# A change to a kernel

A Trainium2 kernel in raw Bass. Each change is traced through the code before it is run; then its result is given, and at the end why.

## The inputs

From the reference program:

~~~python
kernel_name = 'mk_conv_seq_d2_conv_nchw384_r2_5b8438'
~~~

The reference program's inputs, by name, type and shape:

~~~text
x: float32 [16, 192, 56, 56]
L0_conv_pw_w: float32 [192, 192]
L0_conv_pw_g: float32 [192]
L0_conv_pw_b: float32 [192]
L0_conv_pw_m: float32 [192]
L0_conv_pw_v: float32 [192]
L0_conv_dwk_w: float32 [192, 1, 13, 13]
L0_conv_dwk_g: float32 [192]
L0_conv_dwk_b: float32 [192]
L0_conv_dwk_m: float32 [192]
L0_conv_dwk_v: float32 [192]
L0_conv_dw1_w: float32 [192]
L0_conv_dw1_g: float32 [192]
L0_conv_dw1_b: float32 [192]
L0_conv_dw1_m: float32 [192]
L0_conv_dw1_v: float32 [192]
L1_conv_ln1_g: float32 [192]
L1_conv_ln1_b: float32 [192]
L1_conv_ln2_g: float32 [192]
L1_conv_ln2_b: float32 [192]
L1_conv_gamma1: float32 [192]
L1_conv_gamma2: float32 [192]
L1_conv_att_alpha: float32 [4]
L1_conv_att_w1: float32 [192, 1, 1, 1]
L1_conv_att_w3: float32 [192, 1, 3, 3]
L1_conv_att_w5: float32 [192, 1, 5, 5]
L1_conv_att_wk: float32 [192, 192]
L1_conv_att_wv: float32 [192, 192]
L1_conv_att_wr: float32 [192, 192]
L1_conv_att_wo: float32 [192, 192]
L1_conv_sp_decay: float32 [2, 192]
L1_conv_sp_first: float32 [2, 192]
L1_conv_ffn_alpha: float32 [4]
L1_conv_ffn_w1: float32 [192, 1, 1, 1]
L1_conv_ffn_w3: float32 [192, 1, 3, 3]
L1_conv_ffn_w5: float32 [192, 1, 5, 5]
L1_conv_ffn_wk: float32 [768, 192]
L1_conv_ffn_wv: float32 [192, 768]
L1_conv_ffn_wr: float32 [192, 192]
~~~

## The kernel

This version passes the check below. Parts that the changes do not touch are left out, as marked.

~~~python
from contextlib import ExitStack
import concourse.bass as bass
from concourse import mybir
F32 = mybir.dt.float32
F32R = mybir.dt.float32r
ALU = mybir.AluOpType
ACT = mybir.ActivationFunctionType
AX_X = mybir.AxisListType.X
C = 192
W = 56
HW = W * W
CT = 96
KT = C // CT
HID = 4 * C
HT = HID // 128
G = 8
NG = C // G
PJ = W // 2
K13, K5, K3 = 13, 5, 3
PITCH = 62
PXC = 2 * W
PXP = PITCH + W
JC = 4
NCH = PJ // JC
TC = JC * PXC
# ... lines 26 to 44 left out
def free(ap, pattern, offset=0):
    return bass.AP(ap.tensor, ap.offset + offset, [list(ap.ap[0])] + pattern)
def dram(t, offset, pattern):
    return bass.AP(t.tensor, offset, pattern)
def taps_view(ap, k, centre):
    return free(ap, [[PITCH, k], [1, k]], centre - (k // 2) * (PITCH + 1))
def rounded(ap):
    return ap.bitcast(F32R)
def split_matmul(pe, bank, w, x, start, stop):
    (w_hi, w_lo), (x_hi, x_lo) = ([rounded(p) for p in t] for t in (w, x))
    pe.matmul(bank, w_hi, x_hi, start=start, stop=False)
    pe.matmul(bank, w_hi, x_lo, start=False, stop=False)
    return pe.matmul(bank, w_lo, x_hi, start=False, stop=stop)
class Mem:
    def __init__(self, nc, ctx):
        self.nc, self.ctx = nc, ctx
    def sb(self, name, shape, dt=F32):
        return self.ctx.enter_context(self.nc.sbuf_tensor(name, shape, dt))
    def ps(self, name, shape=(128, 512)):
        return self.ctx.enter_context(self.nc.psum_tensor(name, list(shape), F32))
    def sem(self, name):
        return self.ctx.enter_context(self.nc.semaphore(name))
def pair_batch(t, B, b, offset=None):
    row = B * G * PJ
    return dram(t, b * G * PJ if offset is None else offset, [[row, PXC], [PXC * row, NG], [1, G * PJ]])
# ... lines 70 to 72 left out
def copy_pairs(eng, to, of, signal):
    for r in range(2):
        tile, rest = slice(r * PITCH, r * PITCH + W), r * W
        part = []
        for ap in (to, of):
            dims = [list(d) for d in ap.ap]
            if dims[0][1] == PXP:
                part.append(ap[tile])
            else:
                part.append(bass.AP(ap.tensor, ap.offset + rest * dims[0][0], [[dims[0][0], W]] + dims[1:]))
        eng.dma_start(part[0], part[1]).then_inc(signal, 16)
def by_group(t):
    return t[:, :, :].rearrange("p (g c) j -> p g (c j)", g=NG)
def prepare(nc, ins, keep, wpw, shift_pw, f13_d, f5a_d, f5f_d, sa_d, sf_d, bias_d):
    with ExitStack() as ctx:
# ... lines 88 to 95 left out
        _, c13, l13, _ = band(K13)
        _, c5, l5, _ = band(K5)
# ... lines 98 to 115 left out
        stored = m.sem("prep_stored")
# ... lines 117 to 220 left out
def pointwise(nc, B, x, wpw, shift_pw, xpw_d):
    with ExitStack() as ctx:
# ... lines 223 to 225 left out
        NB = 7
        ps = [m.ps(f"pw_ps{i}") for i in range(NB)]
# ... lines 228 to 230 left out
        stored = [m.sem(f"xpw_stored{u}") for u in range(2)]
# ... lines 232 to 245 left out
        def _(pe):
            with pe.Fori(0, B // 2) as i:
                for u in range(2):
                    pe.wait_ge(loaded[u], i * 16 + 16)
                    for jp in range(PAIRS):
                        pe.wait_ge(ps_free, i * (2 * PAIRS) + (u * PAIRS + jp + 1))
                        bank = ps[jp % NB]
                        for q in range(2):
                            j = 2 * jp + q
                            for k in range(KT):
                                mm = pe.matmul(bank[0:PXC, q * C:(q + 1) * C],
# ... lines 257 to 283 left out
def depthwise(nc, B, name, src, parts, k, f_d, dst, bias_d, stats, flipped=False):
# ... lines 285 to 287 left out
    with ExitStack() as ctx:
# ... lines 289 to 300 left out
        ps = [m.ps(f"{name}_ps{i}") for i in range(G)]
        zeroed = m.sem(f"{name}_bands_zeroed")
        w_loaded = [m.sem(f"{name}_band_loaded{u}") for u in range(2)]
# ... lines 304 to 306 left out
        stored = [m.sem(f"{name}_stored{u}") for u in range(2)]
        out_read = m.sem(f"{name}_output_summed")
        sq = m.sb(f"{name}_squares", [PXP, B, G, PJ])
        part = [m.sb(f"{name}_part{n}", [PXP, B, PJ]) for n in range(2)]
# ... lines 311 to 327 left out
        def _(sp):
            def place(g):
                return [g * (PXC * B * G * PJ), g * G, g * (G * length)]
            def load_input(at, u):
                whole = raw[u][:, :, :, :].rearrange("p b c j -> p (b c j)")
# ... lines 333 to 361 left out
        def _(pe):
            pe.sem_inc(conv_done, BASE)
            with pe.Fori(0, NG // 2) as i:
                for n in range(2 * G):
# ... lines 366 to 370 left out
                    for d in order:
                        lo, hi = max(0, -d), min(PJ, PJ - d)
                        at = 2 * PITCH * (dmax - d if flipped else dmax + d)
                        mm = split_matmul(pe, ps[cc][0:PXP, lo * B:hi * B],
# ... lines 375 to 389 left out
        def _(dve):
# ... lines 391 to 398 left out
            by_pixel = lambda t: t[:, :, :, :].rearrange("p b c j -> p b j c")
            with dve.Fori(0, NG // 2) as i:
                for u in range(2):
                    dve.wait_ge(ps_free, i * (2 * G) + (G * (u + 2)))
                    dve.wait_ge(summed, i * 4 + (2 * u + 2))
                    dve.tensor_reduce(part[0][:, :, :], by_pixel(out[u]), AX_X, ALU.add).then_inc(reduced, 1)
                    dve.wait_ge(reduced, i * 4 + (2 * u + 1))
                    dve.tensor_add(s1[:, :], s1[:, :], flat(part[0])).then_inc(summed, 1)
                    dve.tensor_mul(sq[:, :, :, :], out[u][:, :, :, :], out[u][:, :, :, :]).then_inc(out_read, 1)
                    dve.wait_ge(out_read, i * 2 + (u + 3))
                    dve.tensor_reduce(part[1][:, :, :], by_pixel(sq), AX_X, ALU.add).then_inc(reduced, 1)
                    dve.wait_ge(reduced, i * 4 + (2 * u + 2))
                    dve.tensor_add(s2[:, :], s2[:, :], flat(part[1])).then_inc(summed, 1)
        @block.scalar
        def _(act):
            act.sem_inc(ps_free, G)
            for u in range(2):
                act.sem_inc(stored[u], 32)
            def round_parts(i, n):
                u, cc, number, loads = channel(i, n)
                act.wait_ge(conv_done, i * (2 * G) + (n + 1 + BASE - SLOTS))
                if cc == 0:
                    act.wait_ge(w_loaded[u], loads * 32)
# ... lines 422 to 426 left out
            def groups(i, last):
                for n in range(2 * G):
# ... lines 429 to 431 left out
                    if cc == 0:
                        act.wait_ge(stored[u], i * 32 + 32)
# ... lines 434 to 448 left out
            for u in range(2):
                act.wait_ge(stored[u], 32 * (NG // 2 + 1))
def omni(nc, B, name, src, f_d, s_d, dst, rs, ms):
    dmax, _, length, cols = band(K5)
    N = B * PJ
    assert N <= 512
    with ExitStack() as ctx:
# ... lines 456 to 463 left out
        NB = 4
        ps = [m.ps(f"{name}_ps{i}") for i in range(NB)]
# ... lines 466 to 469 left out
        w_loaded = [m.sem(f"{name}_band_loaded{u}") for u in range(2)]
# ... lines 471 to 479 left out
        stored = [m.sem(f"{name}_stored{u}") for u in range(2)]
        block = ctx.enter_context(nc.Block())
        H = G // 2
        BASE = 2 * G
        W_LOADS, IN_LOADS = 48, 32
# ... lines 485 to 489 left out
        def _(sp):
            def place(g):
                return [g * (PXC * B * G * PJ), g * (G * length), g * (G * cols)]
            def load_input(at, u):
                whole = raw[u][:, :, :, :].rearrange("p b c j -> p (b c j)")
                group = dram(src, at[0], [[B * G * PJ, PXC], [1, B * G * PJ]])
                copy_pairs(sp, whole, group, in_loaded[u])
            def load_bands(at, u):
                for r in range(2):
                    sp.dma_start(wt[u][r * PITCH:r * PITCH + W, :, :],
                                 dram(f_d, at[1] + PITCH * r, [[1, W], [length, G], [1, cols]])
                                 ).then_inc(w_loaded[u], 16)
                sp.dma_start(wt[u][W:W + 1, :, :], dram(s_d, at[2], [[G * cols, 1], [cols, G], [1, cols]])
                             ).then_inc(w_loaded[u], 16)
# ... lines 504 to 515 left out
        def _(pe):
            pe.sem_inc(conv_done, BASE)
            with pe.Fori(0, NG // 2) as i:
                for n in range(2 * G):
# ... lines 520 to 524 left out
                    for d in order:
                        lo, hi = max(0, -d), min(PJ, PJ - d)
                        at = 2 * PITCH * (dmax + d)
                        mm = split_matmul(pe, ps[n % NB][0:PXP, lo * B:hi * B],
# ... lines 529 to 531 left out
                    mm.then_inc(conv_done, 1)
# ... lines 533 to 542 left out
        def _(dve):
# ... lines 544 to 551 left out
            def scale(i, g, half):
                u, _, number, loads = channel(i, g * G)
                part = slice(half * H, (half + 1) * H)
# ... lines 555 to 559 left out
            def centre_(i, g, half):
                v = z[g % 2][:, half * H:(half + 1) * H].rearrange("p c j b -> p c (j b)")
                dve.wait_ge(scaled, i * 4 + (2 * g + half + 1))
                dve.tensor_sub(v, v, free(ms_ps, [[0, H], [1, N]])).then_inc(centred, 1)
# ... lines 564 to 582 left out
        def _(act):
            act.sem_inc(ps_free, NB)
            for u in range(2):
                act.sem_inc(stored[u], 32)
            def round_parts(i, n):
                u, cc, number, loads = channel(i, n)
                act.wait_ge(conv_done, i * (2 * G) + (n + 1 + BASE - SLOTS))
                if cc == 0:
                    act.wait_ge(w_loaded[u], loads * W_LOADS)
                act.activation(rounded(wp[n % SLOTS][0][:, :]), wt[u][:, cc, :], ACT.Copy).then_inc(band_high, 1)
# ... lines 593 to 595 left out
            def groups(i, last):
                for n in range(2 * G):
# ... lines 598 to 600 left out
                    if cc == 0:
                        act.wait_ge(stored[u], i * 32 + 32)
                    act.wait_ge(conv_done, i * (2 * G) + (BASE + n + 1))
                    act.activation(out[u][:, :, cc, :], ps[n % NB][0:PXP, 0:N].rearrange("p (j b) -> p b j", b=B),
                                   ACT.Copy).then_inc(ps_free, 1)
# ... lines 606 to 615 left out
            for u in range(2):
                act.wait_ge(stored[u], 32 * (NG // 2 + 1))
def norm_scales(nc, name, s1, s2, minus_one, s1_d=None, s2_d=None):
    with ExitStack() as ctx:
# ... lines 620 to 629 left out
        def _(sp):
            if s1_d is not None:
                sp.wait_ge(cleared, 2)
                copy_pairs(sp, s1[:, :], s1_d, loaded)
                copy_pairs(sp, s2[:, :], s2_d, loaded)
# ... lines 635 to 638 left out
        def _(dve):
            if s1_d is not None:
# ... lines 641 to 644 left out
            dve.wait_ge(step, 1)
            dve.tensor_mul(t[:, :], s1[:, :], s1[:, :]).then_inc(step, 1)
            dve.wait_ge(step, 2)
            dve.scalar_tensor_tensor(s2[:, :], s2[:, :], 1.0 / C, t[:, :], ALU.mult, ALU.subtract
                                     ).then_inc(step, 1)
            dve.wait_ge(step, 3)
            dve.tensor_scalar(s2[:, :], s2[:, :], 0.0, LN_EPS, ALU.max, ALU.add).then_inc(var_ready, 1)
            dve.wait_ge(root, 1)
            dve.reciprocal(s2[:, :], s2[:, :]).then_inc(step, 1)
            dve.wait_ge(step, 4)
            dve.tensor_mul(s1[:, :], s1[:, :], s2[:, :]).then_inc(step, 1)
        @block.scalar
        def _(act):
            act.wait_ge(var_ready, 1)
            act.activation(s2[:, :], s2[:, :], ACT.Sqrt).then_inc(root, 1)
# ... lines 660 to 665 stand in the diff
    with ExitStack() as ctx:
        m = Mem(nc, ctx)
        X = m.sb("mix_pairs", [PXP, C, PJ])
        Y = m.sb("residual_pairs", [PXC, C, PJ])
        xT = m.sb("mixT", [CT, KT, HW])
        kS = m.sb("k_all", [CT, KT, HW])
        vS = m.sb("v_all", [CT, KT, HW])
        rS = m.sb("r_all", [CT, KT, HW])
        att = m.sb("gated_wkv", [CT, KT, HW])
        s1 = m.sb("tok_sum", [PXC, PJ])
        s2 = m.sb("tok_square_sum", [PXC, PJ])
        junk = m.sb("tok_squares", [PXC, C])
        zu_ps = [m.ps(f"proj_ps{i}") for i in range(2)]
        o_ps = [m.ps(f"out_ps{i}") for i in range(2)]
        x_loaded = m.sem("mix_loaded")
        y_loaded = m.sem("residual_loaded")
        pads = m.sem("gaps_cleared")
        zt_ready = m.sem("mixT_in_psum")
# ... lines 684 to 692 left out
        stored = m.sem("tok_stored")
        O = [m.sb(f"run_max{u}", [CT, 1 + QT]) for u in range(RING)]
        AX = [m.sb(f"decay_exponent{u}", [CT, QT]) for u in range(2)]
        A = [m.ps(f"decay_factor{u}") for u in range(2)]
        E = [m.sb(f"input_factor{u}", [CT, QT]) for u in range(RING)]
        EV = [m.sb(f"input_times_v{u}", [CT, QT]) for u in range(2)]
        PQ = m.ps("sums_state", (128, 2, 512))
# ... lines 700 to 787 left out
        def _(sp):
            def load_x(b):
                copy_pairs(sp, by_group(X), pair_batch(mix_d, B, b), x_loaded)
            def load_y(b, offset=None):
                sp.dma_start(by_group(Y), pair_batch(y_d, B, b, offset)).then_inc(y_loaded, 16)
            def store(b, squares, stores):
                sp.wait_ge(sq_done, squares)
                sp.dma_start(pair_batch(tok_d, B, b), by_group(Y)).then_inc(stored, 16)
                for d, t in ((s1_d, s1), (s2_d, s2)):
                    sp.dma_start(dram(d, b * PJ, [[B * PJ, PXC], [1, PJ]]), t[:, :]).then_inc(stored, 16)
                sp.wait_ge(stored, stores)
# ... lines 799 to 801 left out
            sp.wait_ge(zt_ready, ZT)
            load_x(1)
            with sp.Fori(0, B - 2) as i:
                sp.wait_ge(zt_ready, i * ZT + 2 * ZT)
# ... lines 806 to 824 left out
        def _(pe):
# ... lines 826 to 834 left out
            def projected_bank_free(r, t, o):
                turned = r.ct == 0 and t + 1 < NCH
# ... lines 837 to 840 left out
            def turn(r, t):
                for ct in range(KT):
                    bank_free(r, t, ct)
                    for jj in range(JC):
                        tr = pe.transpose(turned_bank(t, ct)[0:CT, jj * PXP:(jj + 1) * PXP],
                                          X[:, ct * CT:(ct + 1) * CT, JC * t + jj], keep.ident[:, :])
                    tr.then_inc(zt_ready, 1)
            def project(r, t):
                if r.ct == 0:
                    pe.wait_ge(xT_ready, r.image(ZT, KT * (t + 1) + KT))
                for o in range(UC):
                    projected_bank_free(r, t, o)
                    for k in range(KT):
                        mm = pe.matmul(projected_bank(r.ct, t, o)[0:CT, 0:TC], keep.wkvr[:, k, o, r.ct * CT:(r.ct + 1) * CT],
                                       xT[:, k, t * TC:(t + 1) * TC], start=(k == 0), stop=(k == KT - 1))
                    mm.then_inc(un_ready, 1)
            def project_out(image, group):
                if group == 0:
                    pe.wait_ge(g_done, image.at(2, 3))
                for jp in (2 * group, 2 * group + 1):
                    pe.wait_ge(tok_done, image.at(PJ, 2 * jp + 1))
                    for q in range(2):
                        j = 2 * jp + q
                        for ct in range(KT):
                            mm = pe.matmul(o_ps[jp % 2][0:PXC, q * C:(q + 1) * C],
                                           att[:, ct, PXC * j:PXC * (j + 1)],
                                           keep.wo[:, ct, :], start=(ct == 0), stop=(ct == KT - 1))
                    mm.then_inc(out_ps_ready, 1)
            def step(i, m_, done=None):
# ... lines 870 to 872 left out
                if r.ct == 0:
                    pe.wait_ge(x_loaded, r.image(32, 32))
# ... lines 875 to 888 left out
        def _(act):
            act.sem_inc(xT_ready, KT)
            act.sem_inc(un_read, UC)
            act.sem_inc(sq_done, 1)
            for sem in (a_exp, e_exp, ln_done, rec_done):
                act.sem_inc(sem, NQ)
            def mix(r, t):
                if r.ct or t >= NCH:
                    return
                need(act, un_ready, r.at(UT, UC * (t + 1) - UT))
                for ct in range(KT):
                    act.wait_ge(zt_ready, r.image(ZT, KT * t + ct + 1))
                    act.activation(xT[:, ct, t * TC:(t + 1) * TC].rearrange("p (j r w) -> p j r w", j=JC, r=2),
                                   transposed(turned_bank(t, ct), reverse=True), ACT.Copy).then_inc(xT_ready, 1)
# ... lines 903 to 910 left out
            def receptance(r):
                act.wait_ge(un_read, r.at(UT, UT + UC))
                act.activation(rS[:, r.ct, :], rS[:, r.ct, :], ACT.Sigmoid).then_inc(sr_done, 1)
# ... lines 914 to 927 left out
            def column_k(unit):
# ... lines 929 to 933 left out
                act.activation(grid(E[unit.slot]), part_of(kS, unit), ACT.Copy).then_inc(kt_done, 1)
# ... lines 935 to 940 left out
            def step(i, m_, done=None):
                steps = stepped(i, m_)
                rows = any(unit.rows for unit in units_of(i, m_))
# ... lines 944 to 973 left out
        def _(pool):
            for sem in (wkv_done, e_arg, a_arg, ev_done):
                pool.sem_inc(sem, NQ)
            def exponents(unit):
# ... lines 978 to 981 left out
                pool.tensor_tensor(e[:, :], k, o[:, 1:1 + QT], ALU.subtract).then_inc(e_arg, 1)
# ... lines 983 to 1016 left out
        def _(dve):
            dve.memset(X[:, :, :], 0.0).then_inc(pads, 1)
            dve.sem_inc(tok_done, 3)
            dve.sem_inc(g_done, 1)
            for sem in (carry_done, o_done, p_done, q_done, n_done, d_done, kept):
                dve.sem_inc(sem, NQ)
            dve.tensor_copy(decay_ps, keep.decay[:, :, :].rearrange("p k n -> p (k n)")).then_inc(decay_kept, 1)
            dve.wait_ge(decay_kept, 1)
            def run_max(unit):
# ... lines 1026 to 1040 left out
                dve.tensor_tensor_scan(o[:, 1:1 + QT], free(unit.decay_ps, [[0, QT]]), k, start,
                                       ALU.add, ALU.max).then_inc(o_done, 1)
# ... lines 1043 to 1055 left out
            def outputs(unit):
                e, ev = E[unit.slot][:, :], EV[unit.slot % 2][:, :]
                dve.wait_ge(q_done, unit.count())
                dve.scalar_tensor_tensor(e, e, unit.bonus, Q, ALU.mult, ALU.add
                                         ).then_inc(d_done, 1)
                dve.wait_ge(p_done, unit.count())
                dve.scalar_tensor_tensor(ev, ev, unit.bonus, P, ALU.mult, ALU.add
# ... lines 1063 to 1070 left out
            def add_residual(image, group):
                if group == 0:
                    dve.wait_ge(y_loaded, image.at(16, 16))
                for j in range(JC * group, JC * (group + 1)):
# ... lines 1075 to 1077 left out
                    dve.scalar_tensor_tensor(Y[:, :, j], o_ps[(j // 2) % 2][0:PXC, q * C:(q + 1) * C], 1.0,
                                             Y[:, :, j], ALU.mult, ALU.add, accum_out=s1[:, j:j + 1]
                                             ).then_inc(tok_done, 1)
            def step(i, m_, done=None):
                steps = stepped(i, m_)
                if steps[0][1] is None:
                    for n in range(2):
                        run_max(steps[n][0])
                for unit, before, after, second in steps:
                    if unit.position == 1 and m_ > 1:
                        gate(Tile(i, m_ - 2))
                    sums(unit)
                    outputs(unit)
                    if second is not None:
                        run_max(second)
                    if done is not None and unit.position in RESIDUAL_AT:
                        add_residual(done, RESIDUAL_AT.index(unit.position))
            supersteps(dve, step)
            gate(Tile(B - 1, 1))
# ... lines 1097 to 1124 stand in the diff
        w_split = m.sem("ffn_weights_split")
        xh_ready = m.sem("ffn_mixT_high")
# ... lines 1127 to 1248 stand in the diff
                    for h in range(HT):
                        pool.wait_ge(kh_ready, i * (CH * HT) + (HT * n + h + 1))
                        pool.tensor_tensor(rounded(kk[n % 2][1][:, h, :]), whole[h % KW][:, :],
                                           kk[n % 2][0][:, h, :], ALU.subtract).then_inc(kl_ready, 1)
            with pool.Fori(0, B // 2 - 1) as i:
                images(i, False)
# ... lines 1255 to 1328 stand in the diff
        self.wkvr = m.sb("kvr_weights", [CT, KT, 3, C])
        self.wo = m.sb("attention_out_weights", [CT, KT, C])
        self.decay = m.sb("wkv_decay", [CT, KT, 2])
        self.bonus = m.sb("wkv_bonus", [CT, KT, 2])
def build(nc, B, ins, out, debug=None):
    scratch = lambda name, shape: (debug or {}).get(name) or nc.dram_tensor(name, shape, F32).ap()
    pair_shape = [NG, PXC, B, G * PJ]
    xpw_d = scratch("x_pointwise", pair_shape)
    y_d = scratch("y_gelu", pair_shape)
    mixa_d = scratch("att_mix", pair_shape)
    tok_d = scratch("tok", pair_shape)
    mixf_d = scratch("ffn_mix", pair_shape)
    f13_d = scratch("flat13", [C, band(K13)[2]])
    f5a_d = scratch("flat5_att", [C, band(K5)[2]])
    f5f_d = scratch("flat5_ffn", [C, band(K5)[2]])
# ... lines 1344 to 1346 left out
    s1_d = scratch("tok_sums", [PXC, B * PJ])
    s2_d = scratch("tok_square_sums", [PXC, B * PJ])
    with ExitStack() as ctx:
        m = Mem(nc, ctx)
        keep = Kept(m)
        with ExitStack() as inner:
            mi = Mem(nc, inner)
            wpw, shift_pw = mi.sb("pointwise_weights", [CT, KT, C]), mi.sb("pointwise_shift", [128, C])
            prepare(nc, ins, keep, wpw, shift_pw, f13_d, f5a_d, f5f_d, sa_d, sf_d, bias_d)
            pointwise(nc, B, ins["x"], wpw, shift_pw, xpw_d)
        with ExitStack() as inner:
            mi = Mem(nc, inner)
            s1, s2 = mi.sb("y_sum", [PXP, B * PJ]), mi.sb("y_square_sum", [PXP, B * PJ])
            depthwise(nc, B, "dw13", xpw_d, PXC, K13, f13_d, y_d, bias_d, (s1, s2), flipped=True)
            norm_scales(nc, "ln1", s1, s2, ins["minus_one"])
            omni(nc, B, "omni1", y_d, f5a_d, sa_d, mixa_d, s2, s1)
        attention(nc, B, keep, mixa_d, y_d, tok_d, s1_d, s2_d)
        with ExitStack() as inner:
            mi = Mem(nc, inner)
            s1, s2 = mi.sb("t_sum", [PXP, B * PJ]), mi.sb("t_square_sum", [PXP, B * PJ])
# ... lines 1367 to 1399 left out
def kernel(**inputs):
# ... lines 1401 to 1403 left out
    B = arrays["x"].shape[0]
    nc = bacc.Bacc("TRN2", target_bir_lowering=False, num_devices=1)
    ins = {n: nc.dram_tensor(n, a.shape, mybir.dt.from_np(a.dtype), kind="ExternalInput").ap()
# ... lines 1407 to 1410 left out
~~~

## The check

Each version is built for the chip and then run in the instruction-level simulator with its race detector on. The run must end, and the outputs must be finite and agree with the reference within bounds. A version can fail by a data race, a semaphore race, a deadlock, NaN or inf, wrong values, a read of memory that it has not written, or a refusal by the build. The simulator fills memory that was never written with NaN and refuses most reads of bytes that still belong to an earlier tile.

## Change 1, to the kernel above

~~~diff
--- before.py
+++ after.py
@@ -660,6 +660,8 @@
 def transposed(bank, reverse=False):
     s = -1 if reverse else 1
     return free(bank[0:CT, :], [[PXP, JC], [s * PITCH, 2], [s, W]], PXP - 1 if reverse else 0)
+def turned(bank, rows):
+    return free(bank[0:rows, :], [[PXC, JC], [-1, PXC]], PXC - 1)
 def by_pixel(ap):
     return ap.rearrange("p (j r w) -> p j r w", j=JC, r=2)
 def attention(nc, B, keep, mix_d, y_d, tok_d, s1_d, s2_d):
@@ -1097,28 +1099,35 @@
             for group in range(NCH):
                 add_residual(Image(B - 1), group)
 def feed_forward(nc, B, ins, keep, mix_d, tok_d, out):
+    C0, C1 = 128, C - 128
     with ExitStack() as ctx:
         m = Mem(nc, ctx)
-        X = [m.sb(f"ffn_mix{u}", [PXP, C, PJ]) for u in range(2)]
-        T = [m.sb(f"ffn_tok{u}", [PXP, C, PJ]) for u in range(2)]
-        wk = m.sb("ffn_wk", [CT, KT, HID])
+        X = [m.sb(f"ffn_mix{u}", [PXC, C, PJ]) for u in range(2)]
+        T = [m.sb(f"ffn_tok{u}", [PXC, C, PJ]) for u in range(2)]
+        wk = [m.sb(f"ffn_wk{n}", [128, HID]) for n in range(2)]
+        wr = [m.sb(f"ffn_wr{n}", [128, C]) for n in range(2)]
         wv = m.sb("ffn_wv", [128, HT, C])
-        wr = m.sb("ffn_wr", [CT, KT, C])
         gam = m.sb("gamma2", [128, C])
-        wk_parts = [m.sb(f"ffn_wk_part{n}", [CT, KT, HID]) for n in range(2)]
-        wv_parts = [m.sb(f"ffn_wv_part{n}", [128, HT, C]) for n in range(2)]
-        wr_parts = [m.sb(f"ffn_wr_part{n}", [CT, KT, C]) for n in range(2)]
-        xT = [[m.sb(f"ffn_mixT{u}_part{n}", [CT, KT, TC]) for n in range(2)] for u in range(2)]
+        wk_hi = [m.sb(f"ffn_wk{n}_high", [128, HID]) for n in range(2)]
+        wk_lo = [m.sb(f"ffn_wk{n}_rest", [(C0, C1)[n], HID]) for n in range(2)]
+        WIDE = C + C
+        wr_parts = [m.sb(f"ffn_wr{n}_parts", [128, WIDE]) for n in range(2)]
+        wv_parts = m.sb("ffn_wv_parts", [128, HT, WIDE])
+        HI, LO, HI_LO, HI1 = slice(0, C0), slice(2 * C1 + C0, WIDE), slice(C0, 2 * C1 + C0), slice(C0, C)
+        x0 = [[m.sb(f"ffn_mixT{u}_part{n}", [C0, TC]) for n in range(2)] for u in range(2)]
+        x1 = [m.sb(f"ffn_mixT{u}_end", [2 * C1, TC]) for u in range(2)]
         kk = [[m.sb(f"hidden{u}_part{n}", [128, HT, TC]) for n in range(2)] for u in range(2)]
         KW = 3
         whole = [m.sb(f"hidden_whole{u}", [128, TC]) for u in range(KW)]
-        sg = [m.sb(f"ffn_gate{u}", [CT, KT, TC]) for u in range(2)]
-        gv = m.sb("gated", [CT, KT, TC])
-        res = [m.sb(f"result{u}", [CT, KT, TC]) for u in range(2)]
-        z_ps = [m.ps(f"f_mixT_ps{i}") for i in range(KT)]
-        t_ps = [m.ps(f"f_tokT_ps{i}") for i in range(KT)]
+        sg = [[m.sb(f"ffn_gate{u}_{c}", [(C0, C1)[c], TC]) for c in range(2)] for u in range(2)]
+        gv = [m.sb(f"gated{c}", [(C0, C1)[c], TC]) for c in range(2)]
+        res = [[m.sb(f"result{u}_{c}", [(C0, C1)[c], TC]) for c in range(2)] for u in range(2)]
+        r_rest = m.sb("ffn_r_rest", [C1, TC])
+        v_rest = m.sb("ffn_out_rest", [C1, TC])
+        z_ps = [m.ps(f"f_mixT_ps{i}") for i in range(2)]
+        t_ps = [m.ps(f"f_tokT_ps{i}") for i in range(2)]
         h_ps = [m.ps(f"f_hid_ps{i}") for i in range(2)]
-        v_ps = [m.ps(f"f_out_ps{i}") for i in range(KT)]
+        v_ps = [m.ps(f"f_out_ps{i}") for i in range(2)]
         w_loaded = m.sem("ffn_weights_loaded")
         w_folded = m.sem("ffn_gamma_folded")
         w_high = m.sem("ffn_weights_high")
@@ -1127,122 +1136,164 @@
         xl_ready = m.sem("ffn_mixT_split")
         kh_ready = m.sem("ffn_hidden_high")
         kl_ready = m.sem("ffn_hidden_split")
-        gaps = m.sem("ffn_gaps_cleared")
         x_loaded = [m.sem(f"ffn_mix_loaded{u}") for u in range(2)]
         t_loaded = [m.sem(f"ffn_tok_loaded{u}") for u in range(2)]
         zt_ready = m.sem("ffn_mixT_in_psum")
         r_ready = m.sem("ffn_r_in_psum")
+        r_end_ready = m.sem("ffn_r_end_in_psum")
+        r_rest_ready = m.sem("ffn_r_rest_copied")
+        r_summed = m.sem("ffn_r_rest_added")
         h_ready = m.sem("ffn_hidden_in_psum")
         g_ready = m.sem("ffn_gate_ready")
         relu_done = m.sem("ffn_hidden_clipped")
         kk_ready = m.sem("ffn_hidden_squared")
         tt_ready = m.sem("ffn_tokT_in_psum")
         v_ready = m.sem("ffn_out_in_psum")
+        v_rest_ready = m.sem("ffn_out_rest_copied")
+        v_summed = m.sem("ffn_out_rest_added")
         gv_done = m.sem("ffn_out_gated")
         res_done = m.sem("result_ready")
         stored = [m.sem(f"result_stored{u}") for u in range(2)]
         block = ctx.enter_context(nc.Block())
         CH = 2 * NCH
+        W_LOADS = 128
+        def hidden_bank(n, h):
+            return h_ps[((HT + 1) * n + 1 + h) % 2]
+        def r_bank(n):
+            return h_ps[(HT + 1) * n % 2]
         @block.tensor
         def _(pe):
-            pe.wait_ge(w_split, 3)
-            pe.wait_ge(gaps, 4)
-            pe.sem_inc(h_ready, 2 * HT)
-            pe.sem_inc(v_ready, 2 * KT)
+            pe.wait_ge(w_split, 6)
             def turn(i, n, src, banks, free_sem, ready):
                 u, t = n // NCH % 2, n % NCH
-                for ct in range(KT):
-                    pe.wait_ge(free_sem, i * (CH * KT) + (KT * n + ct + 1))
+                pe.wait_ge(free_sem, i * (CH * 2) + (2 * n + 2))
+                for c in range(2):
+                    rows, part = ((C0, slice(0, C0)), (C1, slice(C0, C)))[c]
                     for jj in range(JC):
-                        tr = pe.transpose(banks[ct][0:CT, jj * PXP:(jj + 1) * PXP],
-                                          src[u][:, ct * CT:(ct + 1) * CT, JC * t + jj], keep.ident[:, :])
+                        tr = pe.transpose(banks[c][0:rows, jj * PXC:(jj + 1) * PXC],
+                                          src[u][:, part, JC * t + jj], keep.ident[0:PXC, 0:PXC])
                     tr.then_inc(ready, 1)
+            def product(bank, w, x, start, stop=False):
+                return pe.matmul(bank, rounded(w), rounded(x), start=start, stop=stop)
+            def of_input(n, bank, w0_hi, w0_lo, w1_hi, w1_lo):
+                hi, lo = x0[n % 2]
+                end = x1[n % 2]
+                product(bank, w0_hi, hi[:, :], True)
+                product(bank, w0_hi, lo[:, :], False)
+                product(bank, w0_lo, hi[:, :], False)
+                product(bank, w1_hi, end[:, :], False)
+                return product(bank, w1_lo, end[0:C1, :], False, True)
             def images(i, last):
                 for n in range(CH):
-                    pe.wait_ge(xl_ready, i * (CH * KT) + (KT * n + 2 * KT))
-                    for a in range(KT + HT):
-                        if a < KT:
-                            if a == 0:
-                                pe.wait_ge(relu_done, i * (CH * HT) + (HT * n + HT - 1 + 2))
-                            else:
-                                pe.wait_ge(relu_done, i * (CH * HT) + (HT * n + HT + 2))
-                            w, part, M = wr_parts, slice(a * CT, (a + 1) * CT), CT
+                    pe.wait_ge(xl_ready, i * (CH * 2) + (2 * n + 4))
+                    pe.wait_ge(relu_done, i * (CH * HT) + (HT * n - 1 + HT))
+                    of_input(n, r_bank(n)[0:C0, 0:TC], wr_parts[0][:, HI], wr_parts[0][:, LO],
+                             wr_parts[1][:, HI], wr_parts[1][0:C1, LO]).then_inc(r_ready, 1)
+                    for h in range(HT):
+                        if h == 1:
+                            pe.wait_ge(g_ready, i * (CH * 2) + (2 * n + 1 + 2))
                         else:
-                            h = a - KT
-                            if h < 2:
-                                pe.wait_ge(g_ready, i * (CH * KT) + (KT * n + h + 1))
-                            else:
-                                pe.wait_ge(relu_done, i * (CH * HT) + (HT * (n + 1) + h - 1 + 2))
-                            w, part, M = wk_parts, slice(h * 128, (h + 1) * 128), 128
-                        for k in range(KT):
-                            mm = split_matmul(pe, h_ps[a % 2][0:M, 0:TC], [x[:, k, part] for x in w],
-                                              [x[:, k, :] for x in xT[n % 2]], k == 0, k == KT - 1)
-                        mm.then_inc(r_ready if a < KT else h_ready, 1)
+                            pe.wait_ge(relu_done, i * (CH * HT) + (HT * n + max(h - 1, 0) + HT))
+                        part = slice(h * 128, (h + 1) * 128)
+                        of_input(n, hidden_bank(n, h)[:, 0:TC], wk_hi[0][:, part], wk_lo[0][:, part],
+                                 wk_hi[1][:, part], wk_lo[1][:, part]).then_inc(h_ready, 1)
+                    pe.wait_ge(gv_done, i * (CH * 2) + (2 * n + 4))
+                    bank = v_ps[1][:, 0:TC]
+                    hi, lo = x0[n % 2]
+                    product(bank, wr_parts[0][:, HI_LO], hi[:, :], True)
+                    product(v_ps[1][0:C1, 0:TC], wr_parts[0][:, HI1], lo[:, :], False)
+                    product(bank, wr_parts[1][:, HI_LO], x1[n % 2][:, :], False, True).then_inc(r_end_ready, 1)
                     if n + 1 < CH or not last:
                         if (n + 1) % NCH == 0:
-                            pe.wait_ge(x_loaded[(n + 1) // NCH % 2], i * 32 + (32 if n + 1 < CH else 64))
+                            pe.wait_ge(x_loaded[(n + 1) // NCH % 2], i * 16 + (16 if n + 1 < CH else 32))
                         turn(i, n + 1, X, z_ps, xl_ready, zt_ready)
                     if n % NCH == 0:
-                        pe.wait_ge(t_loaded[n // NCH], i * 32 + 32)
+                        pe.wait_ge(t_loaded[n // NCH], i * 16 + 16)
                     turn(i, n, T, t_ps, res_done, tt_ready)
+                    k_hi, k_lo = kk[n % 2]
+                    pe.wait_ge(gv_done, i * (CH * 2) + (2 * n + 3))
                     for h in range(HT):
                         pe.wait_ge(kl_ready, i * (CH * HT) + (HT * n + h + 1 + KW))
-                        for ct in range(KT):
-                            if h == 0:
-                                pe.wait_ge(gv_done, i * (CH * KT) + (KT * n + ct + 1))
-                            mm = split_matmul(pe, v_ps[ct][0:CT, 0:TC],
-                                              [x[:, h, ct * CT:(ct + 1) * CT] for x in wv_parts],
-                                              [x[:, h, :] for x in kk[n % 2]], h == 0, h == HT - 1)
-                            if h == HT - 1:
-                                mm.then_inc(v_ready, 1)
-            pe.wait_ge(x_loaded[0], 32)
+                        first = v_ps[0][0:C0, 0:TC]
+                        product(first, wv_parts[:, h, HI], k_hi[:, h, :], h == 0)
+                        product(first, wv_parts[:, h, HI], k_lo[:, h, :], False)
+                        mm = product(first, wv_parts[:, h, LO], k_hi[:, h, :], False, h == HT - 1)
+                    mm.then_inc(v_ready, 1)
+                    pe.wait_ge(r_summed, i * CH + (n + 1))
+                    pe.wait_ge(g_ready, i * (CH * 2) + (2 * n + 2 + 2))
+                    for h in range(HT):
+                        if h:
+                            product(v_ps[1][0:C1, 0:TC], wv_parts[:, h - 1, HI1], k_lo[:, h - 1, :], False)
+                        if h == HT - 1:
+                            product(v_ps[1][0:C1, 0:TC], wv_parts[:, h, HI1], k_lo[:, h, :], False)
+                        mm = product(bank, wv_parts[:, h, HI_LO], k_hi[:, h, :], h == 0, h == HT - 1)
+                    mm.then_inc(v_ready, 1)
+            pe.wait_ge(x_loaded[0], 16)
             turn(0, 0, X, z_ps, xl_ready, zt_ready)
             with pe.Fori(0, B // 2 - 1) as i:
                 images(i, False)
             images(B // 2 - 1, True)
         @block.scalar
         def _(act):
-            act.wait_ge(w_loaded, 64)
-            for w, parts in ((wk, wk_parts), (wr, wr_parts), (wv, wv_parts)):
-                if w is wv:
-                    act.wait_ge(w_folded, HT)
-                act.activation(rounded(parts[0][:, :, :]), w[:, :, :], ACT.Copy).then_inc(w_high, 1)
+            act.sem_inc(v_ready, 4)
+            act.sem_inc(g_ready, 2)
+            act.wait_ge(w_loaded, W_LOADS)
+            act.activation(rounded(wk_hi[0][:, :]), wk[0][:, :], ACT.Copy).then_inc(w_high, 1)
+            act.activation(rounded(wk_hi[1][:, :]), wk[1][:, :], ACT.Copy).then_inc(w_high, 1)
+            act.activation(rounded(wr_parts[0][:, 0:C]), wr[0][:, :], ACT.Copy).then_inc(w_high, 1)
+            act.activation(rounded(wr_parts[1][:, 0:C]), wr[1][:, :], ACT.Copy).then_inc(w_high, 1)
+            act.wait_ge(w_folded, HT)
+            act.activation(rounded(wv_parts[:, :, 0:C]), wv[:, :, :], ACT.Copy).then_inc(w_high, 1)
             def mix(i, n):
-                act.wait_ge(h_ready, i * (CH * HT) + HT * (n + 1))
-                for ct in range(KT):
-                    act.wait_ge(zt_ready, i * (CH * KT) + (KT * n + ct + 1))
-                    act.activation(rounded(by_pixel(xT[n % 2][0][:, ct, :])),
-                                   transposed(z_ps[ct], reverse=True), ACT.Copy).then_inc(xh_ready, 1)
-            def high_of_hidden(i, n, h):
-                act.wait_ge(kk_ready, i * (CH * HT) + (HT * n + h + 1))
-                act.activation(rounded(kk[n % 2][0][:, h, :]), whole[h % KW][:, :], ACT.Copy
-                               ).then_inc(kh_ready, 1)
+                act.wait_ge(r_end_ready, i * CH + n)
+                high_of_mix(i, n)
+            def high_of_mix(i, n):
+                act.wait_ge(zt_ready, i * (CH * 2) + (2 * n + 1))
+                act.activation(rounded(x0[n % 2][0][:, :]), turned(z_ps[0], C0), ACT.Copy).then_inc(xh_ready, 1)
+                act.wait_ge(zt_ready, i * (CH * 2) + (2 * n + 2))
+                act.activation(rounded(x1[n % 2][0:C1, :]), turned(z_ps[1], C1), ACT.Copy).then_inc(xh_ready, 1)
             def images(i, last):
                 for n in range(CH):
-                    for ct in range(KT):
-                        act.wait_ge(gv_done, i * (CH * KT) + (KT * n + 1))
-                        act.wait_ge(r_ready, i * (CH * KT) + (KT * n + ct + 1))
-                        act.activation(sg[n % 2][:, ct, :], h_ps[ct][0:CT, 0:TC], ACT.Sigmoid
-                                       ).then_inc(g_ready, 1)
-                    act.wait_ge(v_ready, i * (CH * KT) + KT * (n + 1))
+                    act.wait_ge(gv_done, i * (CH * 2) + (2 * n + 1))
+                    act.wait_ge(r_ready, i * CH + (n + 1))
+                    act.activation(sg[n % 2][0][:, :], r_bank(n)[0:C0, 0:TC], ACT.Sigmoid).then_inc(g_ready, 1)
+                    act.wait_ge(v_ready, i * (CH * 2) + (2 * n + 2))
                     for h in range(HT):
-                        act.wait_ge(relu_done, i * (CH * HT) + (HT * (n + 1) + h + 1 + 2))
+                        act.wait_ge(relu_done, i * (CH * HT) + (HT * n + h + 1 + HT))
                         act.activation(whole[h % KW][:, :], whole[h % KW][:, :], ACT.Square).then_inc(kk_ready, 1)
-                        high_of_hidden(i, n, h)
+                        act.wait_ge(kk_ready, i * (CH * HT) + (HT * n + h + 1))
+                        act.activation(rounded(kk[n % 2][0][:, h, :]), whole[h % KW][:, :], ACT.Copy
+                                       ).then_inc(kh_ready, 1)
+                    act.wait_ge(r_end_ready, i * CH + (n + 1))
+                    act.activation(r_rest[:, :], v_ps[1][C1:2 * C1, 0:TC], ACT.Copy).then_inc(r_rest_ready, 1)
                     if n + 1 < CH or not last:
                         mix(i, n + 1)
-            mix(0, 0)
+                    act.wait_ge(gv_done, i * (CH * 2) + (2 * n + 2))
+                    act.wait_ge(r_summed, i * CH + (n + 1))
+                    act.activation(sg[n % 2][1][:, :], v_ps[1][0:C1, 0:TC], ACT.Sigmoid).then_inc(g_ready, 1)
+                    act.wait_ge(v_ready, i * (CH * 2) + (2 * n + 2 + 4))
+                    act.wait_ge(v_summed, i * CH + (n + 1))
+                    act.activation(v_rest[:, :], v_ps[1][C1:2 * C1, 0:TC], ACT.Copy).then_inc(v_rest_ready, 1)
+            high_of_mix(0, 0)
             with act.Fori(0, B // 2 - 1) as i:
                 images(i, False)
             images(B // 2 - 1, True)
         @block.gpsimd
         def _(pool):
-            for t in (*X, *T):
-                pool.memset(t[:, :, :], 0.0).then_inc(gaps, 1)
-            for n, (w, parts) in enumerate(((wk, wk_parts), (wr, wr_parts), (wv, wv_parts))):
-                pool.wait_ge(w_high, n + 1)
-                pool.tensor_tensor(rounded(parts[1][:, :, :]), w[:, :, :], parts[0][:, :, :], ALU.subtract
+            pool.wait_ge(w_high, 2)
+            for n, rows in ((0, C0), (1, C1)):
+                pool.tensor_tensor(rounded(wk_lo[n][0:rows, :]), wk[n][0:rows, :], wk_hi[n][0:rows, :], ALU.subtract
                                    ).then_inc(w_split, 1)
+            pool.wait_ge(w_high, 4)
+            for n, rows in ((0, C0), (1, C1)):
+                w, p = wr[n], wr_parts[n]
+                pool.tensor_tensor(rounded(p[0:rows, C:C + C1]), w[0:rows, C0:C], p[0:rows, C0:C], ALU.subtract)
+                pool.tensor_tensor(rounded(p[0:rows, LO]), w[0:rows, 0:C0], p[0:rows, 0:C0], ALU.subtract
+                                   ).then_inc(w_split, 1)
+            pool.wait_ge(w_high, 5)
+            pool.tensor_tensor(rounded(wv_parts[:, :, C:C + C1]), wv[:, :, C0:C], wv_parts[:, :, C0:C], ALU.subtract)
+            pool.tensor_tensor(rounded(wv_parts[:, :, LO]), wv[:, :, 0:C0], wv_parts[:, :, 0:C0], ALU.subtract
+                               ).then_inc(w_split, 1)
             pool.sem_inc(kl_ready, KW)
             def images(i, last):
                 for n in range(CH):
@@ -1255,74 +1306,93 @@
             images(B // 2 - 1, True)
         @block.vector
         def _(dve):
-            dve.wait_ge(w_loaded, 64)
+            dve.wait_ge(w_loaded, W_LOADS)
             for h in range(HT):
                 dve.tensor_mul(wv[:, h, :], wv[:, h, :], gam[:, :]).then_inc(w_folded, 1)
-            dve.sem_inc(relu_done, HT + 2)
-            dve.sem_inc(gv_done, KT)
-            dve.sem_inc(res_done, KT)
-            dve.sem_inc(xl_ready, KT)
+            dve.wait_ge(w_high, 4)
+            end = wr_parts[1][C1:128, :]
+            dve.tensor_tensor(rounded(end[:, C:C + C1]), end[:, C0:C], end[:, C0:C], ALU.subtract
+                              ).then_inc(w_split, 1)
+            dve.sem_inc(relu_done, HT)
+            dve.sem_inc(gv_done, 4)
+            dve.sem_inc(res_done, 2)
+            dve.sem_inc(xl_ready, 2)
+            dve.sem_inc(v_summed, 1)
             for u in range(2):
-                dve.sem_inc(stored[u], 16)
+                dve.sem_inc(stored[u], 32)
             def rest_of_mix(i, n):
-                for ct in range(KT):
-                    dve.wait_ge(xh_ready, i * (CH * KT) + (KT * n + ct + 1))
-                    dve.tensor_tensor(rounded(by_pixel(xT[n % 2][1][:, ct, :])), transposed(z_ps[ct], reverse=True),
-                                      by_pixel(xT[n % 2][0][:, ct, :]), ALU.subtract).then_inc(xl_ready, 1)
+                hi, lo = x0[n % 2]
+                end = x1[n % 2]
+                dve.wait_ge(xh_ready, i * (CH * 2) + (2 * n + 1))
+                dve.tensor_tensor(rounded(lo[:, :]), turned(z_ps[0], C0), hi[:, :], ALU.subtract).then_inc(xl_ready, 1)
+                dve.wait_ge(xh_ready, i * (CH * 2) + (2 * n + 2))
+                dve.tensor_tensor(rounded(end[C1:2 * C1, :]), turned(z_ps[1], C1), end[0:C1, :], ALU.subtract
+                                  ).then_inc(xl_ready, 1)
             def images(i, last):
                 for n in range(CH):
                     for h in range(HT):
                         dve.wait_ge(kl_ready, i * (CH * HT) + (HT * n + h + 1))
-                        dve.wait_ge(h_ready, i * (CH * HT) + (HT * (n + 2) + h + 1))
-                        bank = h_ps[h % 2][:, 0:TC]
-                        dve.tensor_scalar_max(whole[h % KW][:, :], bank, 0.0).then_inc(relu_done, 1)
+                        dve.wait_ge(h_ready, i * (CH * HT) + (HT * n + h + 1))
+                        dve.tensor_scalar_max(whole[h % KW][:, :], hidden_bank(n, h)[:, 0:TC], 0.0
+                                              ).then_inc(relu_done, 1)
+                    dve.wait_ge(r_rest_ready, i * CH + (n + 1))
+                    end = v_ps[1][0:C1, 0:TC]
+                    dve.tensor_add(end, end, r_rest[:, :]).then_inc(r_summed, 1)
                     if n + 1 < CH or not last:
                         rest_of_mix(i, n + 1)
-                    for ct in range(KT):
-                        dve.wait_ge(v_ready, i * (CH * KT) + (KT * (n + 2) + ct + 1))
-                        dve.wait_ge(g_ready, i * (CH * KT) + (KT * n + ct + 1))
-                        dve.tensor_mul(gv[:, ct, :], v_ps[ct][0:CT, 0:TC], sg[n % 2][:, ct, :]
-                                       ).then_inc(gv_done, 1)
-                    for ct in range(KT):
-                        if ct == 0:
-                            dve.wait_ge(stored[n % 2], i * (16 * NCH) + 16 * (n // 2 + 1))
-                        dve.wait_ge(gv_done, i * (CH * KT) + (KT * (n + 1) + ct + 1))
-                        dve.wait_ge(tt_ready, i * (CH * KT) + (KT * n + ct + 1))
-                        dve.tensor_tensor(by_pixel(res[n % 2][:, ct, :]), by_pixel(gv[:, ct, :]),
-                                          transposed(t_ps[ct]), ALU.add).then_inc(res_done, 1)
+                    dve.wait_ge(v_ready, i * (CH * 2) + (2 * n + 1 + 4))
+                    dve.wait_ge(g_ready, i * (CH * 2) + (2 * n + 1 + 2))
+                    dve.wait_ge(res_done, i * (CH * 2) + (2 * n + 1))
+                    dve.tensor_mul(gv[0][:, :], v_ps[0][0:C0, 0:TC], sg[n % 2][0][:, :]).then_inc(gv_done, 1)
+                    dve.wait_ge(stored[n % 2], i * (32 * NCH) + 32 * (n // 2 + 1))
+                    dve.wait_ge(gv_done, i * (CH * 2) + (2 * n + 1 + 4))
+                    dve.wait_ge(tt_ready, i * (CH * 2) + (2 * n + 1))
+                    dve.tensor_tensor(res[n % 2][0][:, :], gv[0][:, :], t_ps[0][0:C0, 0:TC], ALU.add
+                                      ).then_inc(res_done, 1)
+                    dve.wait_ge(v_rest_ready, i * CH + (n + 1))
+                    dve.tensor_add(end, end, v_rest[:, :]).then_inc(v_summed, 1)
+                    dve.wait_ge(v_summed, i * CH + (n + 1 + 1))
+                    dve.wait_ge(g_ready, i * (CH * 2) + (2 * n + 2 + 2))
+                    dve.wait_ge(res_done, i * (CH * 2) + (2 * n + 2))
+                    dve.tensor_mul(gv[1][:, :], end, sg[n % 2][1][:, :]).then_inc(gv_done, 1)
+                    dve.wait_ge(gv_done, i * (CH * 2) + (2 * n + 2 + 4))
+                    dve.wait_ge(tt_ready, i * (CH * 2) + (2 * n + 2))
+                    dve.tensor_tensor(res[n % 2][1][:, :], gv[1][:, :], t_ps[1][0:C1, 0:TC], ALU.add
+                                      ).then_inc(res_done, 1)
             rest_of_mix(0, 0)
             with dve.Fori(0, B // 2 - 1) as i:
                 images(i, False)
             images(B // 2 - 1, True)
         @block.sync
         def _(sp):
-            for dst, src in [(wk, ins["ffn_wkt"].rearrange("(k p) n -> p k n", p=CT)),
-                             (wv, ins["ffn_wvt"].rearrange("(k p) n -> p k n", p=128)),
-                             (wr, ins["ffn_wrt"].rearrange("(k p) n -> p k n", p=CT))]:
-                sp.dma_start(dst[:, :, :], src).then_inc(w_loaded, 16)
+            for n, rows in ((0, (0, C0)), (1, (0, C1)), (1, (C1, 128))):
+                for dst, src in ((wk[n], ins["ffn_wkt"]), (wr[n], ins["ffn_wrt"])):
+                    sp.dma_start(dst[rows[0]:rows[1], :], src[n * C0:n * C0 + rows[1] - rows[0], :]
+                                 ).then_inc(w_loaded, 16)
+            sp.dma_start(wv[:, :, :], ins["ffn_wvt"].rearrange("(k p) n -> p k n", p=128)).then_inc(w_loaded, 16)
             sp.dma_start(gam[:, :], dram(ins["vecs"], V["gamma2"] * C, [[0, 128], [1, C]])).then_inc(w_loaded, 16)
             def load(b, u):
-                copy_pairs(sp, by_group(X[u]), pair_batch(mix_d, B, b), x_loaded[u])
-                copy_pairs(sp, by_group(T[u]), pair_batch(tok_d, B, b), t_loaded[u])
+                sp.dma_start(by_group(X[u]), pair_batch(mix_d, B, b)).then_inc(x_loaded[u], 16)
+                sp.dma_start(by_group(T[u]), pair_batch(tok_d, B, b)).then_inc(t_loaded[u], 16)
             def images(i, reload):
                 for n in range(CH):
                     u, t = n // NCH, n % NCH
-                    at = i * (2 * C * HW) + (u * C * HW + t * TC)
+                    at = [i * (2 * C * HW) + (u * C * HW + t * TC + c * C0 * HW) for c in range(2)]
                     if reload:
-                        at = sp.snap(at)
-                    sp.wait_ge(res_done, i * (CH * KT) + (KT * (n + 2)))
-                    sp.dma_start(dram(out, at, [[HW, CT], [CT * HW, KT], [1, TC]]), res[n % 2][:, :, :]
-                                 ).then_inc(stored[n % 2], 16)
+                        at = [sp.snap(a) for a in at]
+                    for c in range(2):
+                        sp.wait_ge(res_done, i * (CH * 2) + (2 * n + c + 1 + 2))
+                        sp.dma_start(dram(out, at[c], [[HW, (C0, C1)[c]], [1, TC]]), res[n % 2][c][:, :]
+                                     ).then_inc(stored[n % 2], 16)
                     if t == NCH - 1 and reload:
                         load(i * 2 + (u + 2), u)
-            sp.wait_ge(gaps, 4)
             load(0, 0)
             load(1, 1)
             with sp.Fori(0, B // 2 - 1) as i:
                 images(i, True)
             images(B // 2 - 1, False)
             for u in range(2):
-                sp.wait_ge(stored[u], 16 * (NCH * (B // 2) + 1))
+                sp.wait_ge(stored[u], 32 * (NCH * (B // 2) + 1))
 class Kept:
     def __init__(self, m):
         self.ident = m.sb("identity", [PXP, PXP])
~~~

### Trace

1. Hunks in order.
- `turned(bank, rows)` is a new reversed view of 4 x 112 columns.
- The buffers change from 96+96 channels to C0=128 and C1=64. X and T lose the gap rows. New tiles are `wk_hi`/`wk_lo`, `wr_parts`, `wv_parts`, `x0`, `x1`, `r_rest` and `v_rest`.
- `gaps` goes. `r_end_ready`, `r_rest_ready`, `r_summed`, `v_rest_ready` and `v_summed` come.
- All five engine programs get new counts. The 64-row remainders of r and of the output share `v_ps[1]`.

2. Space, in bytes per partition.
- New: X and T 86016, wk/wr/wv/gam 13056, `wk_hi`+`wk_lo` 12288, `wr_parts` 3072, `wv_parts` 9216, `x0` 7168, `x1` 3584, kk 43008, whole 5376, sg 7168, gv 3584, res 7168, rests 3584. The sum is 204288.
- Old: the same 86016+13056, parts 24576, xT 14336, kk 43008, whole 5376, sg+gv+res 17920. The sum is also 204288.
- `Kept` adds 6648, giving 210936 against about 212800 usable, about 1900 spare and no growth. PSUM stays at 2+2+2+2 = 8 banks.

3. Is every weight byte written before PE reads it?
- w_loaded: six row DMAs, wv and gam make 8 x 16 = 128, which equals `W_LOADS`. wk[1] and wr[1] hold channels 128..191 twice, in rows 0:64 and 64:128.
- w_split: Pool gives 2 (wk), 2 (wr) and 1 (wv), DVE gives 1, total 6. PE waits for all of them, so mixed sources are harmless.
- `wr_parts` columns: HI 0:128, HI1 128:192, HI_LO 128:256, LO 256:384. For part 1, rows 64:128 of 192:256 come from DVE's x - x, a zero. LO rows 64:128 are never written, but PE reads only `wr_parts[1][0:C1, LO]`.
- Two Pool subtractions have no increment; the next one on the same queue carries it. The Trainium skill's PSUM page calls the GpSimd queue strict FIFO. Each core takes its share of the second after finishing the first, and the second completes only when every core's writes have landed. This closes, with some residue over how the detector models Pool.

4. Arithmetic.
- `of_input` adds hi·hi, hi·lo and lo·hi over 128 channels. `w1_hi` (duplicated) times `end` (hi over lo) then gives hi·hi+hi·lo, and `w1_lo` adds lo·hi: three terms in all.
- The r remainder: HI_LO puts the lo-weight sum in rows 64:128. Those rows meet the zeros against the lo half of `x1`, so only lo·hi remains. DVE adds `r_rest` into rows 0:64.
- The output remainder: `k_lo` of h-1 is taken for h=1..5, and `k_lo[5]` at h=5, so all six appear. The final full-bank product has stop.
- `start=True` covers all 128 rows of `v_ps[1]`, so the four quadrants are cleared before the 64-row accumulations.
- The unpadded pair index is 56r+w; `turned` starts at 111 with step -1, and t_ps is read forwards over 448 columns.

5. Hidden banks: r uses 7n%2 and hidden h uses (7n+1+h)%2, so they alternate.
- n=0: r in 0, h0 in 1, h1 in 0. The relu wait for r is 5 against the initial 6.
- h1 waits for g_ready 3, which is 2 plus r's sigmoid.
- h5 waits for relu 10, that is h3 read.
- n=1: r in bank 1, whose last user is h4 of n=0; the wait is 11 = 6+5. h0 waits for 12, h5 read.
- n=13: r waits for 83 = 6+77, which is h4 of n=12.
- relu_done grows by 84 per trip, matching `CH * HT`.

6. `v_ps[1]`, which has the most users. Could PE overwrite what ACT or DVE still reads?
- n=0: PE waits for gv_done 4 (initial) and writes r; r_end_ready 1. ACT copies rows 64:128; r_rest_ready 1. DVE adds; r_summed 1. ACT waits for that and runs the sigmoid; g_ready 4.
- PE waits for r_summed 1 and g_ready 4 before its second sum. v_ready becomes 6.
- ACT waits for 6 and copies `v_rest`. DVE adds, waits for v_summed 2, and multiplies; gv_done 6. PE at n=1 waits for exactly 6.
- Each pair on this bank is chained, so no collision arises.
- `v_ps[0]`: n=1 waits for gv_done 5, the first multiply of n=0.

7. Reuse of SBUF.
- `x0`/`x1`: writing n+1 follows r_end_ready ≥ n+1, while the old reader, r_end of n-1, gave n. DVE's low half follows through xh_ready.
- kk: v_ready ≥ 2n+2 is the second output sum of n-2 (4+2(n-2)+2).
- sg: gv_done 2n+1 and 2n+2 are the multiplies of n-2.
- gv: res_done 2n+1 and 2n+2 are the adds of n-1.
- `r_rest`: ACT waited for r_summed of n-1. `v_rest`: v_summed ≥ n+1 includes DVE's add of n-1.
- res: `stored` starts at 32 and two stores add 32 per use. Chunk 2 waits for 64, the full total, so partial DMA counts cannot satisfy it; 7 x 32 per trip agrees.

8. Cycles? PE at n: r, six hiddens, r end, turn X(n+1), turn T(n), outputs.
- ACT's mix(n+1) needs zt from a turn placed before the outputs. That turn needs xl_ready 2n+4, supplied by DVE in chunk n-1.
- DVE's rest_of_mix(n+1) stands after r_summed, which ACT's second sigmoid needs, so it does not block it.
- ACT's final wait for v_ready 2n+6 needs g_ready 2n+4, issued just before.
- At n=13, X[0] needs x_loaded[0] at 16i+32. SP loads it after chunk 6's results, so it is available. The last trip skips mix. No cycle is found.

9. The initial v_ready 4 now comes from ACT, while PE supplies the rest. Could they mix? PE starts only after w_split, which follows ACT's w_high, later in ACT's program than its sem_inc. xl_ready, res_done, gv_done and v_summed each have DVE alone.

10. Operand rules.
- DVE reads at most one PSUM tensor in each new add, multiply or subtract. PSUM writes are fp32.
- Starts at partitions 0 and 64 are quadrant starts. No DVE op has two SBUF inputs in different quadrants; `end` minus itself has both at 64.
- Every matmul operand was written through `rounded`. GpSimd has no PSUM operand.
- One suspicion: `turned` is [p,4,112] beside flat [p,448] operands, where the old code used `by_pixel`. Element counts agree at 448. The Trainium skill does not say that the dimensions must match, and no printed line shows the builder's view; this remains the open risk.

11. Weighing. No unordered access, missing write or wrong term appears. The riskiest new sharing is `v_ps[1]`, closed by `pe.wait_ge(g_ready, i * (CH * 2) + (2 * n + 2 + 2))` together with the r_summed and gv_done waits. The remaining doubts are the mixed view shapes and the unsignalled Pool writes. The forecast is a pass.

Verdict before the run: it passes the check (chance of passing: 75 in 100).

### Result

The version passed the check. It also gave the right result on a Trainium2 chip.

## Why change 1 passed

A near version failed with a data race:

~~~text
RaceCondition: Serialization hazard (Pool instruction with Q7 core 4 reading SBUF partitions 64-79 then Pool instruction with Q7 core 0 reading SBUF partitions 64-79): the earlier instruction is Pool instruction #2580 and engine Pool is only synchronized with Pool instructions through #2576 when the current instruction issues; two Q7 cores both reading, or both writing, the same 16 SBUF partitions at the same time can corrupt data and hang the Pool engine (seen on trn2 hardware). Make the Pool engine wait for the earlier instruction's completion before it issues the current one.
Earlier instruction:
[cut]
~~~

From that version to this one:

~~~diff
--- before.py
+++ after.py
@@ -1164,5 +1164,5 @@
         @block.tensor
         def _(pe):
-            pe.wait_ge(w_split, 5)
+            pe.wait_ge(w_split, 6)
             def turn(i, n, src, banks, free_sem, ready):
                 u, t = n // NCH % 2, n % NCH
@@ -1289,6 +1289,4 @@
                 w, p = wr[n], wr_parts[n]
                 pool.tensor_tensor(rounded(p[0:rows, C:C + C1]), w[0:rows, C0:C], p[0:rows, C0:C], ALU.subtract)
-                if n == 1:
-                    pool.tensor_tensor(rounded(p[C1:128, C:C + C1]), p[C1:128, C0:C], p[C1:128, C0:C], ALU.subtract)
                 pool.tensor_tensor(rounded(p[0:rows, LO]), w[0:rows, 0:C0], p[0:rows, 0:C0], ALU.subtract
                                    ).then_inc(w_split, 1)
@@ -1312,4 +1310,8 @@
             for h in range(HT):
                 dve.tensor_mul(wv[:, h, :], wv[:, h, :], gam[:, :]).then_inc(w_folded, 1)
+            dve.wait_ge(w_high, 4)
+            end = wr_parts[1][C1:128, :]
+            dve.tensor_tensor(rounded(end[:, C:C + C1]), end[:, C0:C], end[:, C0:C], ALU.subtract
+                              ).then_inc(w_split, 1)
             dve.sem_inc(relu_done, HT)
             dve.sem_inc(gv_done, 4)
~~~

The easiest place to break is the low half of `wr_parts[1]`. Rows 64:128 of its `C:C + C1` columns must be written, and both versions do it with an operand that starts at partition 64.

The deciding rule comes from the message: Q7 cores count from the operand's start partition, and two cores must not both read, or both write, the same 16 partitions without a wait.

The near version put `p[C1:128, ...]` on Pool. There core 0 takes partitions 64-79, while core 4 takes them in a 128-row subtraction starting at 0. The message reports exactly that read pair. The earlier instruction is likely one of the `wr[0]` subtractions; its listing is cut.

Here every printed Pool subtraction starts at partition 0, so each core keeps its own 16 rows. The row-64 work is DVE's: `end = wr_parts[1][C1:128, :]`. `dve.wait_ge(w_high, 4)` puts it after ACT's write of the source columns. `pe.wait_ge(w_split, 6)` makes PE wait for five Pool increments and DVE's one. Pool and DVE write disjoint rows there.

The other new sharing, `v_ps[1]`, is chained through `r_summed`, `g_ready`, `v_ready`, `v_summed` and `gv_done`.

The trace in hindsight. The forecast was right. Step 3 came closest: it counts `w_split` as 2+2+1 from Pool and 1 from DVE. The trace never states that all Pool operands start at partition 0; step 10 checks start quadrants for DVE alone.

Step 3 is false in "Two Pool subtractions have no increment": two source lines, but the `wr` line runs for n=0 and n=1, so three instructions lack one.

The space sums, bank walks and semaphore counts recount correctly. The result settles step 10's doubt about `turned` beside flat operands, which the build accepts, and step 3's doubt about the unsignalled Pool writes, which the detector accepted. The chip also gave the right result.

To carry over. When a change gives Pool an operand starting at a partition other than 0, recompute which Q7 core takes which 16 partitions and compare with neighbouring Pool instructions not separated by a completion wait. If such work moves to another engine, check its wait on the source and the consumer's increment count.
